# A change to a kernel

A Trainium2 kernel in raw Bass. Each change is traced through the code before it is run; then its result is given, and at the end why.

## The inputs

From the reference program:

~~~python
kernel_name = 'mk_adj_ffn_d1_adj_r2_360ab9'
_drawn_inputs = setup_inputs
def setup_inputs(seed: int=0):
    np.random.seed(seed)
    _w = jnp.asarray
    def _rec_inputs():
        import jax
        import jax.numpy as jnp
        _gk = jax.random.key(seed)
        x = -0.0002928 + 1 * jax.random.normal(jax.random.fold_in(_gk, 1), (128, 128, 128), jnp.float32)
        _a = jax.random.bernoulli(jax.random.fold_in(_gk, 2), 0.125, (128, 128, 128))
        _a = jnp.logical_or(_a, jnp.swapaxes(_a, -1, -2))
        _a = jnp.logical_or(_a, jnp.eye(128, dtype=bool))
        _af = _a.astype(jnp.float32)
        _af = _af * jax.random.uniform(jax.random.fold_in(_gk, 3), (128, 128, 128), jnp.float32, 0.05, 1)
        adj = _af
        return (x, adj)
    x, adj = _rec_inputs()
    def _L0_gnn_setup():
        import jax, jax.numpy as jnp
        import numpy as np
        B, N, F_IN, F_OUT = (8, 1024, 128, 128)
        key = jax.random.key(seed)
        k1, k2, k3, k4 = jax.random.split(key, 4)
        node_features = jax.random.normal(k1, (B, N, F_IN), dtype=jnp.float32)
        adj_matrix = jax.random.uniform(k2, (B, N, N), dtype=jnp.float32)
        lim = 1.0 / np.sqrt(F_IN)
        W = jax.random.uniform(k3, (F_OUT, F_IN), minval=-lim, maxval=lim, dtype=jnp.float32)
        b = jax.random.uniform(k4, (F_OUT,), minval=-lim, maxval=lim, dtype=jnp.float32)
        return {'node_features': node_features, 'adj_matrix': adj_matrix, 'W': W, 'b': b}
    _L0_gnn_all = _L0_gnn_setup()
    _L0_gnn_in = {k: v for k, v in _L0_gnn_all.items() if k in ('W', 'b')}
    del _L0_gnn_all
    def _L0_ffn_setup():
        import jax, jax.numpy as jnp
        import numpy as np
        C = 128
        HID = 512
        E = 8
        TEMP = 1.0
        key = jax.random.key(seed)
        ks = jax.random.split(key, 7)
        x = jax.random.normal(ks[0], (8, 8192, C), dtype=jnp.float32)
        W1 = jax.random.normal(ks[1], (C, HID), dtype=jnp.float32) * 0.02
        b1 = jnp.zeros((HID,), dtype=jnp.float32)
        Wg = jax.random.normal(ks[2], (HID, E), dtype=jnp.float32) * 0.02
        bg = jnp.zeros((E,), dtype=jnp.float32)
        Wd = jax.random.normal(ks[3], (E, HID, C), dtype=jnp.float32) * 0.02
        bd = jnp.zeros((E, C), dtype=jnp.float32)
        return {'x': x, 'W1': W1, 'b1': b1, 'Wg': Wg, 'bg': bg, 'Wd': Wd, 'bd': bd}
    _L0_ffn_all = _L0_ffn_setup()
    _L0_ffn_in = {k: v for k, v in _L0_ffn_all.items() if k in ('W1', 'b1', 'Wg', 'bg', 'Wd', 'bd')}
    del _L0_ffn_all
    return {'x': x, 'adj': adj, 'L0_gnn_W': _L0_gnn_in['W'], 'L0_gnn_b': _L0_gnn_in['b'], 'L0_ffn_W1': _L0_ffn_in['W1'], 'L0_ffn_b1': _L0_ffn_in['b1'], 'L0_ffn_Wg': _L0_ffn_in['Wg'], 'L0_ffn_bg': _L0_ffn_in['bg'], 'L0_ffn_Wd': _L0_ffn_in['Wd'], 'L0_ffn_bd': _L0_ffn_in['bd']}
def setup_inputs(seed=0):
    import zlib
    import numpy as np
    out = dict(_drawn_inputs(seed))
    spreads = {'L0_ffn_b1': (0.0, 0.8), 'L0_ffn_bg': (0.0, 0.432), 'L0_ffn_bd': (0.0, 0.587)}
    factors = {'L0_ffn_W1': 5.062, 'L0_ffn_Wg': 4.886, 'L0_ffn_Wd': 6.693}
    for name, (base, spread) in spreads.items():
        noise = np.random.default_rng([zlib.crc32(name.encode()), seed]).standard_normal(out[name].shape)
        drawn = base * np.exp(spread * noise) if base else spread * noise
        out[name] = jnp.asarray(drawn.astype(out[name].dtype))
    for name, factor in factors.items():
        out[name] = (out[name] * factor).astype(out[name].dtype)
    return out
~~~

## The kernel

This version passes the check below. Parts that the changes do not touch are left out, as marked.

~~~python
from contextlib import ExitStack
import concourse.bass as bass
from concourse import mybir
ALU = mybir.AluOpType
ACT = mybir.ActivationFunctionType
AX_X = mybir.AxisListType.X
F32 = mybir.dt.float32
F32R = mybir.dt.float32r
BF16 = mybir.dt.bfloat16
I32 = mybir.dt.int32
P = 128
GRAPHS = 128
TOKENS = GRAPHS * P
D = 128
HID = 512
HC = HID // P
E = 8
T = 4
GROUPS = GRAPHS // T
GT = T * P
EPS = 1e-5
ROW = D + 3 + E
C_MEAN, C_RSTD, C_TOK, C_BELOW = D, D + 1, D + 2, D + 3
REGION = TOKENS + P
TILES = TOKENS // P + E
QUADS = TILES // T
COPIED_BIASES = 2
DVE_TILES = 3
UA, UB = 6, 6
class Step:
    def __init__(self, unroll, k, c):
        self.n = unroll * k + c
        self.slot, self.slot2, self.slot3 = c % unroll, c % 2, c % 3
        self.nth = k + c // unroll
        self.fixed = isinstance(k, int)
def moe_gnn_kernel(nc, x, adj, gnn_w, gnn_b, w1, b1, wg, bg, wd, bd, out):
    with ExitStack() as ctx:
        def sb(name, shape, dt=F32):
            return ctx.enter_context(nc.sbuf_tensor(name, shape, dt))
        def bank(name, shape=(P, 512), dt=F32):
            return ctx.enter_context(nc.psum_tensor(name, list(shape), dt))
        def sem(name):
            return ctx.enter_context(nc.semaphore(name))
        table = nc.dram_tensor("table", [E * REGION + P, ROW], F32).ap()
        ident = sb("ident", [P, P])
        earlier = sb("earlier", [P, P], BF16)
        ones = sb("ones", [P, P], BF16)
        first_wins = sb("first_wins", [P, T, E])
        seed_tok = sb("seed_tok", [P, T], I32)
        group_tokens = sb("group_tokens", [P, T])
        minus_half = sb("minus_half", [P, 2 * T])
        pace = sb("pace", [1, 1])
        pace_out = sb("pace_out", [1, UB])
        gnn_w_sb = sb("gnn_w_sb", [P, D])
        gnn_wt = sb("gnn_wt", [P, D])
        gnn_b_row = sb("gnn_b_row", [1, D])
        gnn_b_rest = sb("gnn_b_rest", [1, 2, D])
        gnn_b_part = sb("gnn_b_part", [1, 3, T, D], BF16)
        gnn_b3 = sb("gnn_b3", [3, GT], BF16)
        w1_sb = sb("w1_sb", [P, HID])
        w1_hi = sb("w1_hi", [P, HID], F32R)
        w1_lo = sb("w1_lo", [P, HID], F32R)
# ... lines 63 to 67 left out
        bd_all = sb("bd_all", [P, E * D])
        x_in = sb("x_in", [P, UA, T, D])
        adj_in = sb("adj_in", [P, UA, T, P])
        bn = sb("bn", [P, 2 * T, 6])
        m_sum = sb("m_sum", [P, 2 * T])
        m_diff = sb("m_diff", [P, 2 * T])
        m_sq = sb("m_sq", [P, 2 * T])
        m_between = sb("m_between", [P, 2 * T])
        m_within = sb("m_within", [P, 2 * T])
        mean1 = sb("mean1", [P, T])
        shift1 = sb("shift1", [P, T])
        deg = sb("deg", [P, 2, T])
        pow_in = sb("pow_in", [P, 3 * T])
        pow_out = sb("pow_out", [P, 2 * T])
        dinv = sb("dinv", [P, 2, T])
        xhat = sb("xhat", [P, T, D])
# ... lines 84 to 87 left out
        rows = sb("rows", [P, UA, T, ROW])
# ... lines 89 to 147 left out
        gnn_in = sem("gnn_in")
        gnn_b_step = sem("gnn_b_step")
# ... lines 150 to 152 left out
        const_pool = sem("const_pool")
# ... lines 154 to 162 left out
        moment_step = sem("moment_step")
# ... lines 164 to 167 left out
        dinv_ok = sem("dinv_ok")
# ... lines 169 to 192 left out
        numbered = sem("numbered")
        scattered = [sem(f"scattered{s}") for s in range(UA)]
        tab_step = sem("tab_step")
        tab_ok = sem("tab_ok")
        fill_ok = sem("fill_ok")
        fill_in = sem("fill_in")
        b_load = [sem(f"b_load{s}") for s in range(UB)]
        tanh_ok = sem("tanh_ok")
        prob_step = sem("prob_step")
        prob_ok = sem("prob_ok")
        bias_ok = sem("bias_ok")
        biased_ok = sem("biased_ok")
        paced = sem("paced")
        yhat_ok = sem("yhat_ok")
        yt_ps = sem("yt_ps")
        yhi_sb = sem("yhi_sb")
        ylo_sb = sem("ylo_sb")
        bh_ps = sem("bh_ps")
        bh_sb = sem("bh_sb")
        y_ps = sem("y_ps")
        res_ok = sem("res_ok")
        stored = [sem(f"stored{s}") for s in range(UB)]
        block = ctx.enter_context(nc.Block())
        def after(eng, s, n):
            if not (isinstance(n, int) and n <= 0):
                eng.wait_ge(s, n)
        out_rows = out.rearrange("b n c -> (b n) c")
        x_view = x.rearrange("(g t) p f -> g p t f", t=T)
        adj_view = adj.rearrange("(g t) p m -> g p t m", t=T)
        A_FIRST, A_LOOP, A_END = -1, 5, GROUPS - 3
        B_LOOP, B_END = 5, QUADS - 5
        assert (A_END - A_LOOP) % UA == 0 and (B_END - B_LOOP) % UB == 0
        def phase_a(eng, body):
            for c in range(A_FIRST, A_LOOP):
                body(0, c)
            with eng.Fori(0, (A_END - A_LOOP) // UA) as k:
                for j in range(UA):
                    body(k, A_LOOP + j)
            for c in range(A_END, GROUPS + 4):
                body(0, c)
        def phase_b(eng, body):
            for c in range(-1, B_LOOP):
                body(0, c)
            with eng.Fori(0, (B_END - B_LOOP) // UB) as k:
                for j in range(UB):
                    body(k, B_LOOP + j)
            for c in range(B_END, QUADS + 1):
                body(0, c)
        def group(k, c):
            if isinstance(k, int) and not 0 <= c < GROUPS:
                return None
            return Step(UA, k, c)
        def quad(k, c):
            if isinstance(k, int) and not 0 <= c < QUADS:
                return None
            return Step(UB, k, c)
        def fill(eng, experts):
            eng.wait_ge(fill_ok, 1)
            for e in experts:
                r = eng.value_load(fill_row[0:1, e:e + 1], min_val=0, max_val=E * REGION - P)
                eng.dma_start(table[bass.ds(r, P)], filler[:]).then_inc(fill_in, 16)
        def table_written(eng):
            eng.wait_ge(fill_in, 16 * (1 + E))
            for s in range(UA):
                eng.wait_ge(scattered[s], 16 * T * len(range(s, GROUPS, UA)))
        def tile_start(eng, n, t):
            return eng.value_load(tile_row[t:t + 1, bass.ds(n, 1)], min_val=0, max_val=E * REGION)
        def expert_column(eng, q, t):
            return eng.value_load(tile_col[t:t + 1, bass.ds(q.n, 1)], min_val=0, max_val=(E - 1) * D)
        def load_tiles(eng, q, tiles):
            for t in tiles:
                r = tile_start(eng, q.n, t)
                eng.dma_start(rows_b[:, q.slot, t], table[bass.ds(r, P)]).then_inc(b_load[q.slot], 16)
        @block.sync
        def _(sp):
            def load_group(g):
                after(sp, x1_ok, g.n - UA + 1)
                sp.dma_start(x_in[:, g.slot], x_view[bass.ds(g.n, 1)].rearrange("a p t f -> (a p) t f")
                             ).then_inc(x_load[g.slot], 16)
                after(sp, at_ps, g.n - UA + 1)
                sp.dma_start(adj_in[:, g.slot], adj_view[bass.ds(g.n, 1)].rearrange("a p t f -> (a p) t f")
                             ).then_inc(a_load[g.slot], 16)
            load_group(Step(UA, 0, 0))
            load_group(Step(UA, 0, 1))
            sp.wait_ge(gnn_b_step, 5)
            for part in range(3):
                sp.dma_start(gnn_b3[part:part + 1], gnn_b_part[:, part].rearrange("a t f -> a (t f)")
                             ).then_inc(gnn_b_in, 16)
            def body(k, c):
                if g := group(k, c + 3):
                    load_group(g)
                if isinstance(k, int) and c == 1:
                    sp.dma_start(bd_all[:], bd.rearrange("(a e) c -> a (e c)", a=1).to_broadcast([P, E * D])
                                 ).then_inc(bd_in, 16)
                    for h in range(HC):
                        sp.dma_start(wd_sb[:, h].rearrange("p (e o) -> p e o", e=E),
                                     wd[:, h * P:(h + 1) * P].rearrange("e p o -> p e o")).then_inc(experts_in, 16)
# ... lines 290 to 300 left out
            def body(k, c):
                q = quad(k, c + UB - 1)
                if q and not (q.fixed and q.n < UB):
                    sp.wait_ge(res_ok, T * (q.n - UB + 1))
                    load_tiles(sp, q, range(T))
            phase_b(sp, body)
        @block.gpsimd
        def _(pool):
            pool.memset(bg_col[:], 0.0).then_inc(const_pool, 1)
            pool.memset(minus_half[:], -0.5)
            pool.memset(bn[:], 0.0)
# ... lines 312 to 323 left out
            pool.iota(first_wins[:], [[0, T], [-1, E]], base=E, channel_multiplier=0,
                      allow_small_or_imprecise_dtypes=True).then_inc(const_pool, 1)
            pool.wait_ge(const_pool, 2)
            pool.affine_select(out=ident[:], in_=ident[:], compare_op=ALU.not_equal, fill=1.0, base=0,
                               pattern=[[-1, P]], channel_multiplier=1)
            pool.affine_select(out=earlier[:], in_=earlier[:], compare_op=ALU.is_gt, fill=0.0, base=0,
                               pattern=[[1, P]], channel_multiplier=-1)
            pool.affine_select(out=upto[:], in_=upto[:], compare_op=ALU.is_ge, fill=0.0, base=0,
                               pattern=[[1, E], [-1, E]], channel_multiplier=0).then_inc(const_pool, 1)
            def powers1(g):
                pool.wait_ge(stat, g.n + 1)
                after(pool, xhat_act, g.n)
                after(pool, xhat_ok, g.n)
                pool.tensor_tensor(pow_out[:], pow_in[:, T:3 * T], minus_half[:], ALU.pow).then_inc(pow1, 1)
            def powers2(g):
                pool.wait_ge(stat, g.n + 3)
                pool.tensor_tensor(rows[:, g.slot, :, C_RSTD], pow_in[:, 0:T], minus_half[:, 0:T], ALU.pow
                                   ).then_inc(pow2, 1)
            def scatter(g):
                pool.wait_ge(row_ok, g.n + 1)
                after(pool, numbered, g.n)
                if not (g.fixed and g.n == GROUPS - 1):
                    pool.tensor_tensor(rows[:, (g.slot + 1) % UA, :, C_TOK], rows[:, g.slot, :, C_TOK],
                                       group_tokens[:], ALU.add).then_inc(numbered, 1)
                for t in range(T):
                    pool.indirect_dma_start(table, bass.IndirectOffsetOnAxis(ap=index[:, g.slot, t:t + 1], axis=0),
                                            rows[:, g.slot, t], None).then_inc(scattered[g.slot], 16)
            def body(k, c):
                if g := group(k, c + 1):
                    powers1(g)
                if g := group(k, c - 1):
                    powers2(g)
                if g := group(k, c - 4):
                    scatter(g)
                if isinstance(k, int) and c == 0:
                    pool.wait_ge(ffn_in, 16 * 4)
                    pool.tensor_copy(wg_sb[:, :, 0:E], wg_in[:]).then_inc(const_pool, 1)
            phase_a(pool, body)
            last_token = pool.to_reg(TOKENS - 1)
            def store(q):
                pool.wait_ge(res_ok, T * (q.n + 1))
                after(pool, paced, q.n)
                pool.tensor_tensor(pace_out[:, q.slot:q.slot + 1], pace[:], pace[:], ALU.add).then_inc(paced, 1)
                for t in range(T):
                    pool.indirect_dma_start(
                        out_rows, bass.IndirectOffsetOnAxis(
                            ap=token[:, q.slot, t:t + 1], axis=0),
                        result[:, q.slot, t], None, bounds_check=last_token, oob_is_err=False,
                    ).then_inc(stored[q.slot], 16)
            def body(k, c):
                if q := quad(k, c - 1):
                    store(q)
            phase_b(pool, body)
            for s in range(UB):
                pool.wait_ge(stored[s], 16 * T * len(range(s, QUADS, UB)))
        @block.tensor
        def _(pe):
            pe.wait_ge(const_pool, 3)
            pe.wait_ge(gnn_in, 16 * 2)
            pe.transpose(ps_f[:, 0:P], gnn_w_sb[:], ident[:]).then_inc(wt_ps, 1)
            pe.wait_ge(wt_sb, 1)
            def xhat_transposes(g):
                pe.wait_ge(xhat_ok, g.n + 1)
                pe.wait_ge(xhat_act, g.n + 1)
                after(pe, at_sb, g.n)
                for t in range(T):
                    last = pe.transpose(ps_a[:, t * P:(t + 1) * P], xhat[:, t], ident[:])
                last.then_inc(xt_ps, 1)
            def adj_transposes(g):
                pe.wait_ge(a_load[g.slot], 16 * (g.nth + 1))
                pe.wait_ge(xt_sb, g.n + 1)
                for t in range(T):
                    last = pe.transpose(ps_a[:, t * P:(t + 1) * P], adj_in[:, g.slot, t], ident[:])
                last.then_inc(at_ps, 1)
            def features(g):
                pe.wait_ge(xt_sb, g.n + 1)
                if g.fixed and g.n == 0:
                    pe.wait_ge(gnn_b_in, 16 * 3)
                after(pe, f_sb, g.n)
                pe.matmul(ps_f[:], ones[0:3, :], gnn_b3[:], start=True, stop=False, skip_group_check=True)
                for t in range(T):
                    last = pe.matmul(ps_f[:, t * D:(t + 1) * D], xhat_t[:, t * P:(t + 1) * P], gnn_wt[:],
                                     start=False, stop=(t == T - 1), skip_group_check=True)
                last.then_inc(f_ps, 1)
            def aggregate(g):
                pe.wait_ge(f_sb, g.n + 1)
                pe.wait_ge(at_sb, g.n + 1)
                after(pe, agg_ok, g.n)
                for t in range(T):
                    last = pe.matmul(ps_u[:, t * D:(t + 1) * D], adj_t[:, t], feats[:, t], start=True, stop=True)
                last.then_inc(u_ps, 1)
            def x2_transposes(g):
                pe.wait_ge(x2hat_ok, g.n + 1)
                after(pe, x2lo_sb, g.n)
                for t in range(T):
                    last = pe.transpose(ps_x[:, t * P:(t + 1) * P], x2hat[:, t], ident[:])
                last.then_inc(x2t_ps, 1)
            def hidden_chunk(g, c):
                if c == 0:
                    pe.wait_ge(x2hi_sb, g.n + 1)
                    pe.wait_ge(x2lo_sb, g.n + 1)
                    if g.fixed and g.n == 0:
                        pe.wait_ge(const_dve, 2)
                after(pe, h_sb, HC * g.n + c - 1)
                w = slice(c * P, (c + 1) * P)
                pe.matmul(ps_h[c % 2][:], w1_hi[:, w], x2hat_hi[:, g.slot2], start=True, stop=False)
                pe.matmul(ps_h[c % 2][:], w1_hi[:, w], x2hat_lo[:, g.slot2], start=False, stop=False)
                pe.matmul(ps_h[c % 2][:], w1_lo[:, w], x2hat_hi[:, g.slot2], start=False, stop=True
                          ).then_inc(h_ps, 1)
            def gate(g):
                pe.wait_ge(h_sb, HC * (g.n + 1))
                if g.fixed and g.n == 0:
                    pe.wait_ge(const_pool, 4)
                after(pe, lt_sb, g.n)
                for c in range(HC):
                    last = pe.matmul(ps_g[32 * c:32 * c + 32], wg_sb[:, c], hidden[:, 0, c], start=True, stop=True)
                last.then_inc(g_ps, 1)
            def logits(g):
                pe.wait_ge(lt_sb, g.n + 1)
                after(pe, row_ok, g.n)
                for t in range(T):
                    last = pe.transpose(ps_r[:, t * P:(t + 1) * P], logits_t[:, t * P:(t + 1) * P], ident[:])
                last.then_inc(l_ps, 1)
            def ranks(g):
                pe.wait_ge(chosen_ok, g.n + 1)
                pe.matmul(rank_ps[:, 0:T], earlier[:], chosen[:], start=True, stop=False, skip_group_check=True)
                for t in range(T):
                    n = T - t
                    last = pe.matmul(rank_ps[:, t + 1:T + 1], ones[:],
                                     chosen[:, t:t + 1].to_broadcast([P, n, E]), start=False, stop=(t == T - 1),
                                     skip_group_check=True)
                last.then_inc(rank_ok, 1)
            def body(k, c):
                nxt, cur, two, three = (group(k, c + d) for d in (1, 0, -2, -3))
                if two:
                    x2_transposes(two)
                if cur:
                    adj_transposes(cur)
                if three:
                    gate(three)
                if cur:
                    features(cur)
                if three:
                    logits(three)
                if two:
                    hidden_chunk(two, 0)
                    hidden_chunk(two, 1)
                if cur:
                    aggregate(cur)
                if three:
                    ranks(three)
                if two:
                    hidden_chunk(two, 2)
                if nxt:
                    xhat_transposes(nxt)
                if two:
                    hidden_chunk(two, 3)
            phase_a(pe, body)
            pe.wait_ge(experts_in, 16 * HC)
            pe.wait_ge(tab_ok, 1)
            def yhat_transposes(q):
                pe.wait_ge(yhat_ok, q.n + 1)
                after(pe, ylo_sb, q.n)
                for t in range(T):
                    last = pe.transpose(ps_x[:, t * P:(t + 1) * P], yhat[:, t], ident[:])
                last.then_inc(yt_ps, 1)
            def hidden_b(q, c):
                if c == 0:
                    pe.wait_ge(yhi_sb, q.n + 1)
                    pe.wait_ge(ylo_sb, q.n + 1)
                after(pe, bh_sb, HC * q.n + c - 1)
                w = slice(c * P, (c + 1) * P)
                pe.matmul(ps_h[c % 2][:], w1_hi[:, w], yhat_hi[:, q.slot2], start=True, stop=False)
                pe.matmul(ps_h[c % 2][:], w1_hi[:, w], yhat_lo[:, q.slot2], start=False, stop=False)
                pe.matmul(ps_h[c % 2][:], w1_lo[:, w], yhat_hi[:, q.slot2], start=False, stop=True
                          ).then_inc(bh_ps, 1)
            def expert(q, t, col):
                if t == 0:
                    pe.wait_ge(bh_sb, HC * (q.n + 1))
                after(pe, res_ok, T * (q.n - 1) + t + 1)
                for c in range(HC):
                    last = pe.matmul(ps_y[t][:, 0:D], hidden[:, q.slot2, c, t * P:(t + 1) * P],
                                     wd_sb[:, c, bass.ds(col, D)], start=(c == 0), stop=(c == HC - 1))
                last.then_inc(y_ps, 1)
# ... lines 508 to 531 left out
        def _(act):
            act.dma_start(gnn_w_sb[:], gnn_w).then_inc(gnn_in, 16)
            act.dma_start(gnn_b_row[:], gnn_b.rearrange("(a f) -> a f", a=1)).then_inc(gnn_in, 16)
            act.dma_start(w1_sb[:], w1).then_inc(ffn_in, 16)
            act.dma_start(b1_col[:], b1.rearrange("(c p) -> p c", p=P), allow_slow_non_contiguous=True
                          ).then_inc(ffn_in, 16)
            act.dma_start(wg_in[:], wg.rearrange("(c p) e -> p c e", p=P)).then_inc(ffn_in, 16)
            act.wait_ge(const_pool, 1)
            act.dma_start(bg_col[0:E], bg.rearrange("(e a) -> e a", a=1)).then_inc(ffn_in, 16)
            def normalize1(g):
                act.wait_ge(shift1_ok, g.n + 1)
                after(act, xt_ps, g.n)
                for t in range(DVE_TILES, T):
                    last = act.activation(xhat[:, t], x_in[:, g.slot, t], ACT.Identity, bias=shift1[:, t:t + 1],
                                          scale=pow_out[:, t:t + 1])
                last.then_inc(xhat_act, 1)
            def xhat_copy(g):
                act.wait_ge(xt_ps, g.n + 1)
                after(act, f_ps, g.n)
                act.copy(xhat_t[:], ps_a[:]).then_inc(xt_sb, 1)
            def adj_copy(g):
                act.wait_ge(at_ps, g.n + 1)
                after(act, u_ps, g.n)
                act.copy(adj_t[:].rearrange("p t m -> p (t m)"), ps_a[:]).then_inc(at_sb, 1)
            def feats_copy(g):
                act.wait_ge(f_ps, g.n + 1)
                act.wait_ge(dinv_ok, g.n + 1)
                after(act, u_ps, g.n)
                for t in range(T):
                    last = act.activation(feats[:, t], ps_f[:, t * D:(t + 1) * D], ACT.Copy,
                                          scale=dinv[:, g.slot2, t:t + 1])
                last.then_inc(f_sb, 1)
            def relu(g):
                act.wait_ge(u_ps, g.n + 1)
                after(act, x1_ok, g.n)
                for t in range(T):
                    last = act.activation(agg[:, t], ps_u[:, t * D:(t + 1) * D], ACT.Relu,
                                          scale=dinv[:, g.slot2, t:t + 1])
                last.then_inc(agg_ok, 1)
            def x2_copy(g):
                act.wait_ge(x2t_ps, g.n + 1)
                after(act, h_ps, HC * (g.n - 1))
                act.copy(x2hat_hi[:, g.slot2], ps_x[:]).then_inc(x2hi_sb, 1)
            def gelu(g, c):
                act.wait_ge(h_ps, HC * g.n + c + 1)
                if g.fixed and g.n == 0 and c == 0:
                    act.wait_ge(ffn_in, 16 * 4)
                after(act, g_ps, g.n)
                act.activation(hidden[:, 0, c], ps_h[c % 2][:], ACT.Gelu, bias=b1_col[:, c:c + 1]).then_inc(h_sb, 1)
            def logits_copy(g):
                act.wait_ge(g_ps, g.n + 1)
                after(act, l_ps, g.n)
                act.activation(logits_t[:], ps_g[:], ACT.Identity, bias=bg_col[:, 0:1]).then_inc(lt_sb, 1)
            def body(k, c):
                nxt, cur, two, three = (group(k, c + d) for d in (1, 0, -2, -3))
                if two:
                    x2_copy(two)
                if cur:
                    adj_copy(cur)
                if three:
                    logits_copy(three)
                if cur:
                    feats_copy(cur)
                if two:
                    gelu(two, 0)
                    gelu(two, 1)
                if nxt:
                    normalize1(nxt)
                if cur:
                    relu(cur)
                if two:
                    gelu(two, 2)
                if nxt:
                    xhat_copy(nxt)
                if two:
                    gelu(two, 3)
            phase_a(act, body)
            fill(act, range(E // 2, E))
# ... lines 610 to 612 left out
            for t in range(T // 2, T):
                act.dma_start(rows_b[:, 0, t], table[bass.ds(first[t - T // 2], P)]).then_inc(b_load[0], 16)
            load_tiles(act, Step(UB, 0, 1), range(T // 2, T))
            def yhat_copy(q):
                act.wait_ge(yt_ps, q.n + 1)
                after(act, bh_ps, HC * (q.n - 1))
                act.copy(yhat_hi[:, q.slot2], ps_x[:]).then_inc(yhi_sb, 1)
            def gelu_b(q, c):
                act.wait_ge(bh_ps, HC * q.n + c + 1)
                after(act, y_ps, T * (q.n - 1))
                act.activation(hidden[:, q.slot2, c], ps_h[c % 2][:], ACT.Gelu, bias=b1_col[:, c:c + 1]
                               ).then_inc(bh_sb, 1)
            def copy_bias(q, t):
                if t == 0:
                    after(act, biased_ok, q.n - 1)
                ins = act.copy(bias_copy[:, q.slot2, t], bd_all[:, bass.ds(expert_column(act, q, t), D)])
                if t == COPIED_BIASES - 1:
                    ins.then_inc(bias_ok, 1)
            def tanh(q):
                act.wait_ge(b_load[q.slot], 16 * T * (q.nth + 1))
                after(act, prob_ok, q.n)
                act.activation(tanh_half[:], rows_b[:, q.slot, :, C_BELOW:C_BELOW + E], ACT.Tanh, scale=0.5
                               ).then_inc(tanh_ok, 1)
# ... lines 636 to 653 left out
        def _(dve):
            dve.wait_ge(const_pool, 2)
            dve.tensor_copy(rows[:, 0, :, C_TOK], seed_tok[:])
            dve.tensor_copy(tile_no[:], tile_no_i[:])
            dve.tensor_scalar(base[:], region_i[:], float(P), None, ALU.mult)
            dve.tensor_scalar(region0[:], region_i[:], float(P), None, ALU.mult).then_inc(v1_setup, 1)
            dve.wait_ge(v1_setup, 1)
            dve.tensor_scalar(filler[:, C_TOK:C_TOK + 1], base[:, 0:1], 0.0, float(TOKENS),
                              ALU.mult, ALU.add).then_inc(v1_setup, 1)
            dve.wait_ge(wt_ps, 1)
            dve.tensor_copy(gnn_wt[:], ps_f[:, 0:P]).then_inc(wt_sb, 1)
            dve.wait_ge(gnn_in, 16 * 2)
            rest = [gnn_b_row[:], gnn_b_rest[:, 0], gnn_b_rest[:, 1]]
            for part in range(3):
                if part:
                    dve.wait_ge(gnn_b_step, 2 * part)
                dve.tensor_copy(gnn_b_part[:, part], rest[part].rearrange("a (t f) -> a t f", t=1).to_broadcast(
                    [1, T, D])).then_inc(gnn_b_step, 1)
                if part < 2:
                    dve.wait_ge(gnn_b_step, 2 * part + 1)
                    dve.tensor_tensor(rest[part + 1], rest[part], gnn_b_part[:, part, 0], ALU.subtract
                                      ).then_inc(gnn_b_step, 1)
            def split_w1():
                dve.wait_ge(ffn_in, 16 * 4)
                dve.tensor_copy(w1_hi[:], w1_sb[:]).then_inc(const_dve, 1)
                dve.wait_ge(const_dve, 1)
                dve.tensor_tensor(w1_lo[:], w1_sb[:], w1_hi[:].bitcast(F32), ALU.subtract).then_inc(const_dve, 1)
            def low2(g):
                dve.wait_ge(x2hi_sb, g.n + 1)
                after(dve, h_ps, HC * (g.n - 1))
                dve.tensor_tensor(x2hat_lo[:, g.slot2], ps_x[:], x2hat_hi[:, g.slot2].bitcast(F32), ALU.subtract
                                  ).then_inc(x2lo_sb, 1)
            def statistics(far, one, four, n):
                def x1_tile(t):
                    if one:
                        return dve.bn_stats(bn[:, t], rows[:, one.slot, t, 0:D])
                if far:
                    dve.wait_ge(x_load[far.slot], 16 * (far.nth + 1))
                    for t in range(T):
                        last = dve.bn_stats(bn[:, T + t], x_in[:, far.slot, t])
                if one:
                    dve.wait_ge(agg_ok, one.n + 1)
                    after(dve, scattered[one.slot], 16 * T * one.nth)
                    dve.tensor_tensor(rows[:, one.slot, :, 0:D], agg[:], x_in[:, one.slot], ALU.add).then_inc(x1_ok, 1)
                if four:
                    dve.wait_ge(rank_ok, four.n + 1)
                    dve.tensor_tensor(place[:], rank_ps[:, 0:T], base[:].rearrange("p (a e) -> p a e", a=1
                                      ).to_broadcast([P, T, E]), ALU.add).then_inc(place_step, 1)
                if one:
                    dve.wait_ge(x1_ok, one.n + 1)
                x1_tile(0)
                if four:
                    dve.wait_ge(place_step, 2 * four.n + 1)
                    dve.tensor_tensor(place_own[:], place[:], chosen[:], ALU.mult).then_inc(place_step, 1)
                    dve.tensor_tensor(base[:], base[:], rank_ps[:, T], ALU.add)
                x1_tile(1)
                if four:
                    dve.wait_ge(place_step, 2 * four.n + 2)
                    with nc.allow_low_precision("whole numbers below 2^24, seven of eight are zero"):
                        dve.tensor_reduce(index[:, four.slot], place_own[:], AX_X, ALU.add).then_inc(row_ok, 1)
                x1_tile(2)
                last = x1_tile(3) or last if one or far else None
                if not (far or one):
                    return
                last.then_inc(moment_step, 1)
                even, odd = bn[:, :, 0:3], bn[:, :, 3:6]
                dve.wait_ge(moment_step, 3 * n + 1)
                if far:
                    after(dve, pow1, far.n)
                    dve.wait_ge(deg_ok, far.n + 1)
                    dve.scalar_tensor_tensor(pow_in[:, 2 * T:3 * T], deg[:, far.slot2], 0.0, deg[:, far.slot2],
                                             ALU.is_equal, ALU.add)
                dve.tensor_tensor(m_sum[:], even[:, :, 1], odd[:, :, 1], ALU.add)
                dve.tensor_tensor(m_diff[:], even[:, :, 1], odd[:, :, 1], ALU.subtract)
                dve.tensor_tensor(m_sq[:], even[:, :, 2], odd[:, :, 2], ALU.add).then_inc(moment_step, 1)
                dve.wait_ge(moment_step, 3 * n + 2)
                dve.scalar_tensor_tensor(m_between[:], m_diff[:], 0.25, m_diff[:], ALU.mult, ALU.mult)
                dve.tensor_scalar(m_within[:], m_sq[:], 1.0 / D, EPS, ALU.mult, ALU.add).then_inc(moment_step, 1)
                if far:
                    dve.tensor_scalar(mean1[:], m_sum[:, T:2 * T], 0.5, None, ALU.mult)
                if one:
                    after(dve, pow2, one.n)
                    dve.tensor_scalar(rows[:, one.slot, :, C_MEAN], m_sum[:, 0:T], 0.5, None, ALU.mult)
                dve.wait_ge(moment_step, 3 * n + 3)
                dve.tensor_tensor(pow_in[:, 0:2 * T], m_within[:], m_between[:], ALU.add).then_inc(stat, 1)
            def normalize2(g, first, end):
                if first == 0:
                    dve.wait_ge(pow2, g.n + 1)
                    after(dve, x2t_ps, g.n)
                for t in range(first, end):
                    r = rows[:, g.slot, t]
                    last = dve.tensor_scalar(x2hat[:, t], r[:, 0:D], r[:, C_MEAN:C_MEAN + 1], r[:, C_RSTD:C_RSTD + 1],
                                             ALU.subtract, ALU.mult)
                if end == T:
                    last.then_inc(x2hat_ok, 1)
            def degrees(g):
                dve.wait_ge(a_load[g.slot], 16 * (g.nth + 1))
                after(dve, dinv_ok, g.n - 1)
                dve.tensor_reduce(deg[:, g.slot2], adj_in[:, g.slot], AX_X, ALU.add).then_inc(deg_ok, 1)
            def choose_and_normalize(three, nxt, one):
                def normalize_tile(t):
                    if nxt:
                        last = dve.tensor_scalar(xhat[:, t], x_in[:, nxt.slot, t], mean1[:, t:t + 1],
                                                 pow_out[:, t:t + 1], ALU.subtract, ALU.mult)
                        if t == DVE_TILES - 1:
                            last.then_inc(xhat_ok, 1)
                if three:
                    below = rows[:, three.slot, :, C_BELOW:C_BELOW + E]
                    dve.wait_ge(l_ps, three.n + 1)
                    dve.tensor_reduce(logit[:], partial_ps, AX_X, ALU.add).then_inc(choose_step, 1)
                    dve.wait_ge(choose_step, 5 * three.n + 1)
                    dve.tensor_reduce(top[:], logit[:], AX_X, ALU.max).then_inc(choose_step, 1)
                if nxt:
                    dve.wait_ge(pow1, nxt.n + 1)
                    after(dve, agg_ok, nxt.n - 1)
                    dve.scalar_tensor_tensor(dinv[:, nxt.slot2], deg[:, nxt.slot2], 0.0, pow_out[:, T:2 * T], ALU.not_equal,
                                             ALU.mult).then_inc(dinv_ok, 1)
                    after(dve, xhat_act, nxt.n)
                    dve.scalar_tensor_tensor(shift1[:], mean1[:], -1.0, pow_out[:, 0:T], ALU.mult, ALU.mult
                                             ).then_inc(shift1_ok, 1)
                    after(dve, xt_ps, nxt.n)
                if three:
                    dve.wait_ge(choose_step, 5 * three.n + 2)
                    dve.tensor_tensor(below, logit[:], top[:].rearrange("p (t a) -> p t a", a=1).to_broadcast(
                        [P, T, E]), ALU.subtract).then_inc(choose_step, 1)
                normalize_tile(0)
                if three:
                    dve.wait_ge(choose_step, 5 * three.n + 3)
                    dve.scalar_tensor_tensor(cand[:], below, 0.0, first_wins[:], ALU.is_equal, ALU.mult
                                             ).then_inc(choose_step, 1)
                normalize_tile(1)
# ... lines 785 to 787 left out
                for t in range(2, DVE_TILES):
                    normalize_tile(t)
                if one:
                    normalize2(one, 0, 1)
                if three:
                    dve.wait_ge(choose_step, 5 * three.n + 5)
                    after(dve, place_step, 2 * three.n)
                    dve.tensor_tensor(chosen[:], cand[:], best[:].rearrange("p (t a) -> p t a", a=1).to_broadcast(
                        [P, T, E]), ALU.is_equal).then_inc(chosen_ok, 1)
                if one:
                    normalize2(one, 1, T)
            def body(k, c):
                far, nxt, one, two, three, four = (group(k, c + d) for d in (2, 1, -1, -2, -3, -4))
                if isinstance(k, int) and c == A_FIRST:
                    degrees(nxt)
                statistics(nxt, one, four, Step(UA, k, c + 1).n)
                if two:
                    low2(two)
                if far:
                    degrees(far)
                choose_and_normalize(three, nxt, one)
                if isinstance(k, int) and c == 0:
                    split_w1()
            phase_a(dve, body)
            steps = [0]
            def link(ins):
                steps[0] += 1
                ins.then_inc(tab_step, 1)
                dve.wait_ge(tab_step, steps[0])
            dve.wait_ge(row_ok, GROUPS)
            dve.tensor_copy(fill_row[:], base[0:1, :]).then_inc(fill_ok, 1)
            link(dve.tensor_tensor(count_f[:], base[0:T, :], region0[0:T, :], ALU.subtract))
            link(dve.tensor_scalar(count_i[:], count_f[:], float(P - 1), None, ALU.add))
            link(dve.tensor_scalar(ntile_i[:], count_i[:], P.bit_length() - 1, None, ALU.logical_shift_right))
            link(dve.tensor_copy(ntile_f[:], ntile_i[:]))
            link(dve.tensor_tensor(ntile_upto[:], upto[:], ntile_f[:].rearrange("p (a e) -> p a e", a=1).to_broadcast(
                [T, E, E]), ALU.mult))
            link(dve.tensor_scalar(jump[:], ntile_f[:], -float(P), float(REGION), ALU.mult, ALU.add))
            link(dve.tensor_reduce(last_tile[:], ntile_upto[:], AX_X, ALU.add))
            link(dve.tensor_tensor(passed[:], tile_no[:].rearrange("p (j a) -> p j a", a=1).to_broadcast([T, QUADS, E]),
                                   last_tile[:].rearrange("p (a e) -> p a e", a=1).to_broadcast([T, QUADS, E]),
                                   ALU.is_ge))
            link(dve.tensor_tensor(jumped[:], passed[:], jump[:].rearrange("p (a e) -> p a e", a=1).to_broadcast(
                [T, QUADS, E]), ALU.mult))
            link(dve.tensor_reduce(tile_e[:], passed[:], AX_X, ALU.add))
            link(dve.tensor_reduce(tile_r[:], jumped[:], AX_X, ALU.add))
# ... lines 834 to 837 left out
            def normalize_b(q):
                dve.wait_ge(b_load[q.slot], 16 * T * (q.nth + 1))
                after(dve, yt_ps, q.n)
                for t in range(T):
                    r = rows_b[:, q.slot, t]
                    last = dve.tensor_scalar(yhat[:, t], r[:, 0:D], r[:, C_MEAN:C_MEAN + 1], r[:, C_RSTD:C_RSTD + 1],
                                             ALU.subtract, ALU.mult)
                last.then_inc(yhat_ok, 1)
            def low_part(q):
                dve.wait_ge(yhi_sb, q.n + 1)
                dve.tensor_tensor(yhat_lo[:, q.slot2], ps_x[:], yhat_hi[:, q.slot2].bitcast(F32), ALU.subtract
                                  ).then_inc(ylo_sb, 1)
            def probability(q):
                dve.wait_ge(tanh_ok, q.n + 1)
                dve.tensor_scalar(soft[:], tanh_half[:], -1.0, 1.0, ALU.mult, ALU.add).then_inc(prob_step, 1)
                dve.wait_ge(prob_step, 4 * q.n + 1)
                dve.reciprocal(soft_r[:], soft[:]).then_inc(prob_step, 1)
                dve.wait_ge(prob_step, 4 * q.n + 2)
                dve.tensor_reduce(soft_sum[:], soft_r[:], AX_X, ALU.add).then_inc(prob_step, 1)
                dve.wait_ge(prob_step, 4 * q.n + 3)
                dve.tensor_scalar(denom[:], soft_sum[:], 2.0, -float(E), ALU.mult, ALU.add).then_inc(prob_step, 1)
                dve.wait_ge(prob_step, 4 * q.n + 4)
                dve.reciprocal(prob[:, q.slot2], denom[:]).then_inc(prob_ok, 1)
            def add_bias(q):
                dve.wait_ge(prob_ok, q.n + 1)
# ... lines 863 to 873 left out
            def results(q, t):
                dve.wait_ge(y_ps, T * q.n + t + 1)
                if t == 0:
                    dve.wait_ge(biased_ok, q.n + 1)
                    after(dve, stored[q.slot], 16 * T * q.nth)
                    dve.tensor_copy(token[:, q.slot], rows_b[:, q.slot, :, C_TOK])
                dve.scalar_tensor_tensor(result[:, q.slot, t], ps_y[t][:, 0:D], prob[:, q.slot2, t:t + 1],
                                         biased[:, q.slot2, t], ALU.mult, ALU.add).then_inc(res_ok, 1)
            def body(k, c):
                prev, cur, nxt, far = quad(k, c - 1), quad(k, c), quad(k, c + 1), quad(k, c + 2)
# ... lines 884 to 900 left out
_INS = ["x", "adj", "L0_gnn_W", "L0_gnn_b", "L0_ffn_W1", "L0_ffn_b1", "L0_ffn_Wg", "L0_ffn_bg", "L0_ffn_Wd",
        "L0_ffn_bd"]
def kernel(**inputs):
# ... lines 904 to 909 left out
    for name in _INS:
        a = _np.ascontiguousarray(inputs[name])
        arrays[f"in_{name}_dram"] = a
        args.append(nc.dram_tensor(f"in_{name}_dram", a.shape, _mybir.dt.from_np(a.dtype), kind="ExternalInput").ap())
    result = nc.dram_tensor("out_0_dram", (GRAPHS, P, D), F32, kind="ExternalOutput").ap()
# ... lines 915 to 918 left out
~~~

## The check

Each version is built for the chip and then run in the instruction-level simulator with its race detector on. The run must end, and the outputs must be finite and agree with the reference within bounds. A version can fail by a data race, a semaphore race, a deadlock, NaN or inf, wrong values, a read of memory that it has not written, or a refusal by the build. The simulator fills memory that was never written with NaN and refuses most reads of bytes that still belong to an earlier tile. The race detector takes semaphore waits and drains, with what follows from them, as order. Queue order serves between TensorE's matmuls and transposes, except in the row-tile case below; on another engine it does not order a compute instruction's write after an earlier compute instruction's read, whatever the distance. It also counts as data races, when nothing orders them, two engines on one PSUM bank and 32-partition quadrant, reads included; two matmuls from different row tiles of one tiling mode into one bank and quadrant; and two Pool instructions in which different Q7 cores both read or both write the same 16 partitions, the cores being counted from each operand's start partition. A wait on an engine's compute instruction covers its earlier compute instructions. Most reads of SBUF or PSUM bytes last written under another tensor's name are refused, padding included.

## Change 1, to the kernel above

~~~diff
--- before.py
+++ after.py
@@ -50,6 +50,7 @@
         group_tokens = sb("group_tokens", [P, T])
         minus_half = sb("minus_half", [P, 2 * T])
         pace = sb("pace", [1, 1])
+        gelu_warm = sb("gelu_warm", [1, 1])
         pace_out = sb("pace_out", [1, UB])
         gnn_w_sb = sb("gnn_w_sb", [P, D])
         gnn_wt = sb("gnn_wt", [P, D])
@@ -202,7 +203,6 @@
         prob_ok = sem("prob_ok")
         bias_ok = sem("bias_ok")
         biased_ok = sem("biased_ok")
-        paced = sem("paced")
         yhat_ok = sem("yhat_ok")
         yt_ps = sem("yt_ps")
         yhi_sb = sem("yhi_sb")
@@ -219,8 +219,8 @@
         out_rows = out.rearrange("b n c -> (b n) c")
         x_view = x.rearrange("(g t) p f -> g p t f", t=T)
         adj_view = adj.rearrange("(g t) p m -> g p t m", t=T)
-        A_FIRST, A_LOOP, A_END = -1, 5, GROUPS - 3
-        B_LOOP, B_END = 5, QUADS - 5
+        A_FIRST, A_LOOP, A_END = -1, UA + 1, GROUPS - 7
+        B_LOOP, B_END = UB + 1, QUADS - 9
         assert (A_END - A_LOOP) % UA == 0 and (B_END - B_LOOP) % UB == 0
         def phase_a(eng, body):
             for c in range(A_FIRST, A_LOOP):
@@ -361,10 +361,12 @@
             phase_a(pool, body)
             last_token = pool.to_reg(TOKENS - 1)
             def store(q):
-                pool.wait_ge(res_ok, T * (q.n + 1))
-                after(pool, paced, q.n)
-                pool.tensor_tensor(pace_out[:, q.slot:q.slot + 1], pace[:], pace[:], ALU.add).then_inc(paced, 1)
-                for t in range(T):
+                if not q.fixed:
+                    pool.wait_ge(res_ok, T * (q.n + 1))
+                    pool.tensor_tensor(pace_out[:, q.slot:q.slot + 1], pace[:], pace[:], ALU.add)
+                for t in range(T):
+                    if q.fixed:
+                        pool.wait_ge(res_ok, T * q.n + t + 1)
                     pool.indirect_dma_start(
                         out_rows, bass.IndirectOffsetOnAxis(
                             ap=token[:, q.slot, t:t + 1], axis=0),
@@ -463,17 +465,19 @@
                     gate(three)
                 if cur:
                     features(cur)
+                if two and not cur:
+                    hidden_chunk(two, 0)
                 if three:
                     logits(three)
-                if two:
+                if two and cur:
                     hidden_chunk(two, 0)
                     hidden_chunk(two, 1)
                 if cur:
                     aggregate(cur)
+                if two:
+                    hidden_chunk(two, 2)
                 if three:
                     ranks(three)
-                if two:
-                    hidden_chunk(two, 2)
                 if nxt:
                     xhat_transposes(nxt)
                 if two:
@@ -538,6 +542,7 @@
             act.dma_start(wg_in[:], wg.rearrange("(c p) e -> p c e", p=P)).then_inc(ffn_in, 16)
             act.wait_ge(const_pool, 1)
             act.dma_start(bg_col[0:E], bg.rearrange("(e a) -> e a", a=1)).then_inc(ffn_in, 16)
+            act.activation(gelu_warm[:], pace[:], ACT.Gelu)
             def normalize1(g):
                 act.wait_ge(shift1_ok, g.n + 1)
                 after(act, xt_ps, g.n)
@@ -594,9 +599,10 @@
                     feats_copy(cur)
                 if two:
                     gelu(two, 0)
-                    gelu(two, 1)
                 if nxt:
                     normalize1(nxt)
+                if two:
+                    gelu(two, 1)
                 if cur:
                     relu(cur)
                 if two:
@@ -662,17 +668,18 @@
                               ALU.mult, ALU.add).then_inc(v1_setup, 1)
             dve.wait_ge(wt_ps, 1)
             dve.tensor_copy(gnn_wt[:], ps_f[:, 0:P]).then_inc(wt_sb, 1)
-            dve.wait_ge(gnn_in, 16 * 2)
-            rest = [gnn_b_row[:], gnn_b_rest[:, 0], gnn_b_rest[:, 1]]
-            for part in range(3):
-                if part:
-                    dve.wait_ge(gnn_b_step, 2 * part)
-                dve.tensor_copy(gnn_b_part[:, part], rest[part].rearrange("a (t f) -> a t f", t=1).to_broadcast(
-                    [1, T, D])).then_inc(gnn_b_step, 1)
-                if part < 2:
-                    dve.wait_ge(gnn_b_step, 2 * part + 1)
-                    dve.tensor_tensor(rest[part + 1], rest[part], gnn_b_part[:, part, 0], ALU.subtract
-                                      ).then_inc(gnn_b_step, 1)
+            def split_gnn_b():
+                dve.wait_ge(gnn_in, 16 * 2)
+                rest = [gnn_b_row[:], gnn_b_rest[:, 0], gnn_b_rest[:, 1]]
+                for part in range(3):
+                    if part:
+                        dve.wait_ge(gnn_b_step, 2 * part)
+                    dve.tensor_copy(gnn_b_part[:, part], rest[part].rearrange("a (t f) -> a t f", t=1).to_broadcast(
+                        [1, T, D])).then_inc(gnn_b_step, 1)
+                    if part < 2:
+                        dve.wait_ge(gnn_b_step, 2 * part + 1)
+                        dve.tensor_tensor(rest[part + 1], rest[part], gnn_b_part[:, part, 0], ALU.subtract
+                                          ).then_inc(gnn_b_step, 1)
             def split_w1():
                 dve.wait_ge(ffn_in, 16 * 4)
                 dve.tensor_copy(w1_hi[:], w1_sb[:]).then_inc(const_dve, 1)
@@ -684,6 +691,7 @@
                 dve.tensor_tensor(x2hat_lo[:, g.slot2], ps_x[:], x2hat_hi[:, g.slot2].bitcast(F32), ALU.subtract
                                   ).then_inc(x2lo_sb, 1)
             def statistics(far, one, four, n):
+                last = None
                 def x1_tile(t):
                     if one:
                         return dve.bn_stats(bn[:, t], rows[:, one.slot, t, 0:D])
@@ -707,34 +715,36 @@
                     dve.tensor_tensor(place_own[:], place[:], chosen[:], ALU.mult).then_inc(place_step, 1)
                     dve.tensor_tensor(base[:], base[:], rank_ps[:, T], ALU.add)
                 x1_tile(1)
+                x1_tile(2)
+                last = x1_tile(3) or last
+                if last:
+                    last.then_inc(moment_step, 1)
                 if four:
                     dve.wait_ge(place_step, 2 * four.n + 2)
                     with nc.allow_low_precision("whole numbers below 2^24, seven of eight are zero"):
                         dve.tensor_reduce(index[:, four.slot], place_own[:], AX_X, ALU.add).then_inc(row_ok, 1)
-                x1_tile(2)
-                last = x1_tile(3) or last if one or far else None
-                if not (far or one):
-                    return
-                last.then_inc(moment_step, 1)
-                even, odd = bn[:, :, 0:3], bn[:, :, 3:6]
-                dve.wait_ge(moment_step, 3 * n + 1)
                 if far:
                     after(dve, pow1, far.n)
                     dve.wait_ge(deg_ok, far.n + 1)
                     dve.scalar_tensor_tensor(pow_in[:, 2 * T:3 * T], deg[:, far.slot2], 0.0, deg[:, far.slot2],
                                              ALU.is_equal, ALU.add)
-                dve.tensor_tensor(m_sum[:], even[:, :, 1], odd[:, :, 1], ALU.add)
+                if not last:
+                    return
+                even, odd = bn[:, :, 0:3], bn[:, :, 3:6]
+                dve.wait_ge(moment_step, 4 * n + 1)
+                dve.tensor_tensor(m_sum[:], even[:, :, 1], odd[:, :, 1], ALU.add).then_inc(moment_step, 1)
                 dve.tensor_tensor(m_diff[:], even[:, :, 1], odd[:, :, 1], ALU.subtract)
                 dve.tensor_tensor(m_sq[:], even[:, :, 2], odd[:, :, 2], ALU.add).then_inc(moment_step, 1)
-                dve.wait_ge(moment_step, 3 * n + 2)
-                dve.scalar_tensor_tensor(m_between[:], m_diff[:], 0.25, m_diff[:], ALU.mult, ALU.mult)
-                dve.tensor_scalar(m_within[:], m_sq[:], 1.0 / D, EPS, ALU.mult, ALU.add).then_inc(moment_step, 1)
+                dve.wait_ge(moment_step, 4 * n + 2)
                 if far:
                     dve.tensor_scalar(mean1[:], m_sum[:, T:2 * T], 0.5, None, ALU.mult)
                 if one:
+                    dve.tensor_scalar(rows[:, one.slot, :, C_MEAN], m_sum[:, 0:T], 0.5, None, ALU.mult)
                     after(dve, pow2, one.n)
-                    dve.tensor_scalar(rows[:, one.slot, :, C_MEAN], m_sum[:, 0:T], 0.5, None, ALU.mult)
-                dve.wait_ge(moment_step, 3 * n + 3)
+                dve.wait_ge(moment_step, 4 * n + 3)
+                dve.scalar_tensor_tensor(m_between[:], m_diff[:], 0.25, m_diff[:], ALU.mult, ALU.mult)
+                dve.tensor_scalar(m_within[:], m_sq[:], 1.0 / D, EPS, ALU.mult, ALU.add).then_inc(moment_step, 1)
+                dve.wait_ge(moment_step, 4 * n + 4)
                 dve.tensor_tensor(pow_in[:, 0:2 * T], m_within[:], m_between[:], ALU.add).then_inc(stat, 1)
             def normalize2(g, first, end):
                 if first == 0:
@@ -766,8 +776,8 @@
                 if nxt:
                     dve.wait_ge(pow1, nxt.n + 1)
                     after(dve, agg_ok, nxt.n - 1)
-                    dve.scalar_tensor_tensor(dinv[:, nxt.slot2], deg[:, nxt.slot2], 0.0, pow_out[:, T:2 * T], ALU.not_equal,
-                                             ALU.mult).then_inc(dinv_ok, 1)
+                    dve.scalar_tensor_tensor(dinv[:, nxt.slot2], deg[:, nxt.slot2], 0.0, pow_out[:, T:2 * T],
+                                             ALU.not_equal, ALU.mult).then_inc(dinv_ok, 1)
                     after(dve, xhat_act, nxt.n)
                     dve.scalar_tensor_tensor(shift1[:], mean1[:], -1.0, pow_out[:, 0:T], ALU.mult, ALU.mult
                                              ).then_inc(shift1_ok, 1)
@@ -801,6 +811,8 @@
                 if isinstance(k, int) and c == A_FIRST:
                     degrees(nxt)
                 statistics(nxt, one, four, Step(UA, k, c + 1).n)
+                if isinstance(k, int) and c == A_FIRST:
+                    split_gnn_b()
                 if two:
                     low2(two)
                 if far:
~~~

### Trace

1. Hunks in order.
   - New SBUF `gelu_warm` [1,1].
   - Semaphore `paced` removed.
   - `A_LOOP` 5→7, `A_END` 29→25, `B_LOOP` 5→7, `B_END` 29→25.
   - `store`: the pacing add runs only in the loop and carries no increment. Fixed quads wait on `res_ok` per tile.
   - PE body: order and conditions of the `hidden_chunk` calls into `ps_h`, with `h_ps`.
   - ACT: an added Gelu from `pace` to `gelu_warm`; `gelu(two, 1)` moves after `normalize1`.
   - DVE: the bias split becomes `split_gnn_b`. `statistics` is reordered, with `moment_step` at 4 per trip.
   - `dinv` is only rewrapped.
   - `split_gnn_b()` is called once, at c = -1.

2. Loop bounds. GROUPS = 32, so phase A loops over 7..24, 18 trips, 18/6 = 3. QUADS = 136/4 = 34, so B_END = 25 and again 18/6 = 3. In the loop the largest group is 24+3 = 27 and the smallest is 7-4 = 3. In phase B the largest is 24+5 = 29. All are in range, and slots still follow c % 6. The asserts hold.

3. `moment_step`. Trip n runs from 0 (c = -1) to 33 (c = 32). Each has `far` or `one`, so each adds four: the last `bn_stats`, `m_sum`, `m_sq`, `m_within`. The waits are 4n+1..4n+4.
   - Trip 0: 1, 2, 3, 4. Trip 10: 41..44. Trip 33: 133..136.
   - `mean1` reads `m_sum` after 4n+2, which `m_sum` gives.
   - `m_between` reads `m_diff` after 4n+3, given by `m_sq`, which covers `m_diff` before it.
   - `pow_in[:, 0:2 * T]` follows 4n+4. `after(dve, pow2, one.n)` still stands ahead of it, and the earlier `pow1` reader is covered by `after(dve, pow1, far.n)`, or at n = 32 by the `pow1` wait in the choice step.
   - The early write of `C_MEAN` touches a slot whose old scatter was waited for before `x1_ok`.

   These orders close.

4. `split_gnn_b` at c = -1. SP waits `gnn_b_step` ≥ 5 after loading groups 0 and 1. DVE needs `x_load`, `a_load`, then the Pool's nothing, for its first `statistics` and `degrees(nxt)`. Those loads precede SP's wait, so the five increments come. PE's `gnn_b_in` wait is met afterwards.

5. `store`. For fixed q, tile t waits T*q.n + t + 1, exactly the increment of `results(q, t)`; the `token` copy precedes the t = 0 increment on DVE and is covered. The remaining question is the pacing add: it writes `pace_out` slot c%6 again six quads later, and `paced` is gone. DVE's `stored[q.slot]` wait before `res_ok` gives a chain through DMAs issued after the earlier add. Whether that counts as completion of the add is not shown. This stays a lesser doubt.

6. The added activation. ACT runs `act.wait_ge(const_pool, 1)`, one DMA, then `act.activation(gelu_warm[:], pace[:], ACT.Gelu)`. Who writes `pace`? The Pool block begins `pool.memset(bg_col[:], 0.0).then_inc(const_pool, 1)`; that first instruction alone gives value 1. The next increment is the one on `first_wins`, and `upto` gives the third. No printed line writes `pace`; lines 312 to 323, among the omitted ones, may hold its memset. Could any hidden writer be ordered before ACT's read?
   - On Pool, nothing precedes the `bg_col` memset, so a Pool writer comes after value 1.
   - DVE starts with `dve.wait_ge(const_pool, 2)`, later still.
   - ACT's own printed start has no write of `pace`, and its waits up to here are this one only.
   - SP's printed start writes none.

   The Trainium skill's architecture page says that engines run in parallel and meet only through semaphores. The bytes of `pace` are therefore written either unordered beside this read or after it. The original reader was Pool itself in phase B, far later. The finding is a data race on `pace` near the kernel's start. If the read runs first, the bytes are also unwritten.

7. ACT order: `gelu(two, 1)` after `normalize1(nxt)`. `normalize1` waits `shift1_ok`, which depends on `pow1` and `agg_ok` up to nxt.n-1, that is the previous trip's `relu`, not the current one. PE's `aggregate(cur)` stands after chunk 1, which needs only `h_sb` from chunk 0. No cycle appears here.

8. PE body where `two` exists and `cur` does not: c = 32 and 33, groups 30 and 31. The calls are `hidden_chunk(two, 0)` under `if two and not cur`, then the pair 0, 1 only under `if two and cur`, then 2, then 3. Chunk 1 is never issued. At c = 32, `h_ps` starts from 120.
   - Chunk 0 gives 121 and `gelu(30, 0)` brings `h_sb` to 121.
   - Chunk 2 waits `h_sb` ≥ 121 and gives `h_ps` 122, so `gelu(30, 1)` reads the stale `ps_h[1]`.
   - Chunk 3 waits 122 and gives 123, and `gelu(30, 2)` passes.
   - `gelu(30, 3)` waits `h_ps` ≥ 124.

   At c = 33 PE reaches `gate(30)`, which waits `h_sb` ≥ 124, before any chunk of group 31. ACT waits for PE and PE for ACT. This is a certain hang at the end of phase A.

9. `gelu_warm` itself: [1,1] fp32 SBUF in and out is legal for ScalarE, and nothing reads the output.

10. Ranking. Two faults are certain: the unordered read of `pace` at the start of ACT's stream, and the hang at c = 32/33. The `pace` access is met thousands of instructions earlier, while the hang is reached only if the run gets past it. With the race detector on during the run, the forecast is a data race first. The main alternative is the hang, should races be reported only after the run.

Verdict before the run: it fails with a data race (chance of passing: 2 in 100).

### Result

The version failed with a data race.

~~~text
RaceCondition: Single-core race (core 0)
READ(pace) without proper synchronization with prior op WRITE(pace) which is Pool instruction #10, but this READ is only synchronized with Pool instructions through #5.
Prior Instruction I-1622 :  PL Memset out=[dt.float32@pace_set:[[1, 1], [1, 1]]] mode=Const constant=0 
Current Instruction I-7710 : ACT Activation out=[dt.float32@gelu_warm_set:[[1, 1], [1, 1]]] in=[dt.float32@pace_set:[[1, 1], [1, 1]], 0, 1, 0] func=ActivationFunctionType.Gelu 
~~~

## Why change 1 failed

Another version passed the same check. Against the failing version:

~~~diff
--- before.py
+++ after.py
@@ -203,6 +203,7 @@
         prob_ok = sem("prob_ok")
         bias_ok = sem("bias_ok")
         biased_ok = sem("biased_ok")
+        paced = sem("paced")
         yhat_ok = sem("yhat_ok")
         yt_ps = sem("yt_ps")
         yhi_sb = sem("yhi_sb")
@@ -363,7 +364,8 @@
             def store(q):
                 if not q.fixed:
                     pool.wait_ge(res_ok, T * (q.n + 1))
-                    pool.tensor_tensor(pace_out[:, q.slot:q.slot + 1], pace[:], pace[:], ALU.add)
+                after(pool, paced, q.n)
+                pool.tensor_tensor(pace_out[:, q.slot:q.slot + 1], pace[:], pace[:], ALU.add).then_inc(paced, 1)
                 for t in range(T):
                     if q.fixed:
                         pool.wait_ge(res_ok, T * q.n + t + 1)
@@ -471,6 +473,7 @@
                     logits(three)
                 if two and cur:
                     hidden_chunk(two, 0)
+                if two:
                     hidden_chunk(two, 1)
                 if cur:
                     aggregate(cur)
@@ -542,6 +545,7 @@
             act.dma_start(wg_in[:], wg.rearrange("(c p) e -> p c e", p=P)).then_inc(ffn_in, 16)
             act.wait_ge(const_pool, 1)
             act.dma_start(bg_col[0:E], bg.rearrange("(e a) -> e a", a=1)).then_inc(ffn_in, 16)
+            act.wait_ge(const_pool, 2)
             act.activation(gelu_warm[:], pace[:], ACT.Gelu)
             def normalize1(g):
                 act.wait_ge(shift1_ok, g.n + 1)
~~~

ACT executes `act.wait_ge(const_pool, 1)`, issues one DMA, then runs `act.activation(gelu_warm[:], pace[:], ACT.Gelu)`. The value 1 comes from `pool.memset(bg_col[:], 0.0).then_inc(const_pool, 1)`. The message calls the memset of `pace`, I-1622, Pool instruction #10, and says the read I-7710 is synchronized only through #5, which is likely the `bg_col` memset. The memset of `pace` is in left-out lines and nothing orders it before the read. The deciding rule comes from the check's text and the message: a wait on a compute instruction covers it and the compute instructions before it on its engine, none later. Before the change the only printed reads of `pace` were on Pool itself in phase B, behind `pool.wait_ge(const_pool, 2)` and far more.

The added `act.wait_ge(const_pool, 2)` waits for the `first_wins` iota. Since the version passed, the memset evidently precedes it. This is real order, so it cures the race.

On a chip the engines also run in parallel and meet only at semaphores (the Trainium skill, architecture page), so the read could take old bytes. But the result goes to `gelu_warm`, which no printed line reads, so this race alone should change no output (not run). The separate lost `hidden_chunk(two, 1)` would hang a chip (not run).

The trace in hindsight. Step 6 decided it: value 1 of `const_pool` reaches only the `bg_col` memset, while `pace` is written later on Pool. It rested partly on left-out lines, but excluded every place where a writer could be ordered early; the message confirms a Pool memset at #10. One side remark in step 7 is false: chunk 1 does not need `h_sb` from chunk 0 of its own group. It waits for `HC * g.n + 1 - 1`, that is `HC * g.n`, which the previous group's `gelu` of chunk 3 gives; that step's conclusion of no cycle stands. Step 8 recounts correctly: `h_ps` goes 120, 121, 122, 123, and `gelu(30, 3)` needs 124 while `gate(30)` needs `h_sb` at 124. That second fault never ran; the passing version lacks it, because `if two:` now stands before `hidden_chunk(two, 1)`. The doubt in step 5 about the pacing add is not settled by this result.

To carry over. When an added instruction reads a constant from a new engine, find which increment the last wait there actually reaches, and check that the constant's writer stands at or before it on the writing engine.
